# A change to a kernel

A Trainium2 kernel in raw Bass. Each change is traced through the code before it is run; then its result is given, and at the end why.

## The inputs

From the reference program:

~~~python
kernel_name = 'mk_sandwich_d1_jaxref_r4_e4b3e1'
~~~

The reference program's inputs, by name, type and shape:

~~~text
L0_attn_x: float32 [8, 512, 256]
L0_attn_W_qkv: float32 [768, 256]
L0_attn_W_o: float32 [256, 256]
L0_attn_W_LTM: float32 [16, 16, 16]
L0_attn_V_gs: float32 [16]
L0_attn_V_T0: float32 [16]
L0_attn_beta_tau: float32 [16]
L0_attn_beta_gm: float32 [16]
L0_attn_C_ch: float32 [16]
L0_attn_gamma: float32 [16]
L0_attn_alpha_ppd: float32 [1]
L0_attn_IC_threshold: float32 [1]
L0_ffn_W_fc: float32 [1024, 256]
L0_ffn_W_proj: float32 [256, 1024]
~~~

## The kernel

This version passes the check below. Parts that the changes do not touch are left out, as marked.

~~~python
from contextlib import ExitStack
import numpy as np
import concourse.bass as bass
from concourse import mybir
F32 = mybir.dt.float32
F32R = mybir.dt.float32r
ALU = mybir.AluOpType
ACT = mybir.ActivationFunctionType
AX = mybir.AxisListType
B, L, D, H, DK, F = 8, 512, 256, 16, 16, 1024
P = 128
KT = D // P
HALVES = KT
HH = H // HALVES
TILES = L // P
FT = F // P
GRP = 4
SLOTS = 16
HS = SLOTS // HALVES
NS = 4
NZ = 8
LN_EPS = 1e-5
STEPS, BETA, THRESHOLD = 5, 0.9, 1.0
def spike_count(y):
    mem, spikes = np.float32(0), 0
    for _ in range(STEPS):
        reset = np.float32(mem - np.float32(THRESHOLD) > 0)
        mem = np.float32(np.float32(BETA) * mem + y) - reset * np.float32(THRESHOLD)
        spikes += int(mem - np.float32(THRESHOLD) > 0)
    return spikes
def spike_drives():
    out = []
    for k in range(1, STEPS + 1):
        low, high = np.float32(0), np.float32(2)
        while np.nextafter(low, high, dtype=np.float32) < high:
            mid = np.float32((low + high) / 2)
            low, high = (mid, high) if spike_count(mid) < k else (low, mid)
        out.append(float(low))
    return out
DRIVES = spike_drives()
def step_features(s):
    j = s % HS
    first = j // 2 + 8 * (j % 2)
    return s // HS, (first, first + 4)
def build(nc, x, w_qkv, w_o, w_fc, w_proj, w_ltm, head_params, shared_params, ident, head_mask, pick, out):
    ctx = ExitStack()
    with ctx:
        def sb(name, shape, dt=F32):
            return ctx.enter_context(nc.sbuf_tensor(name, shape, dt))
        def ps(name, shape):
            return ctx.enter_context(nc.psum_tensor(name, shape, F32))
        def sem(name):
            return ctx.enter_context(nc.semaphore(name))
# ... lines 54 to 58 left out
        ident_sb = sb("ident_sb", [P, P])
# ... lines 60 to 68 left out
        rch = sb("rch", [P, HALVES])
        ret = sb("ret", [P, HALVES * DK])
        coef = sb("coef", [P, HALVES * DK])
        wblk = sb("wblk", [P, HALVES, DK, HH])
        summer = sb("summer", [P, HALVES, 4, GRP, 4 * HH])
        eps_sb = sb("eps_sb", [P, 2])
        held = sb("held", [P, 1])
        ksum = sb("ksum", [P, KT, H])
        stats = [sb(f"stats{i}", [P, TILES, 6]) for i in range(4)]
        moments = [sb(f"moments{i}", [P, TILES, 2]) for i in range(4)]
        dev = [sb(f"dev{i}", [P, TILES]) for i in range(4)]
        rdev = [sb(f"rdev{i}", [P, TILES]) for i in range(4)]
        nmr = [sb(f"nmr{i}", [P, TILES]) for i in range(4)]
# ... lines 82 to 88 left out
        krx = sb("krx", [P, TILES * HH, DK])
        kf = sb("kf", [P, HALVES, L])
        qf = sb("qf", [P, HALVES, L])
        vf = sb("vf", [P, L])
        vh = sb("vh", [P, HALVES, L], F32R)
        vl = sb("vl", [P, HALVES, L], F32R)
        hebb = sb("hebb", [P, 2, 2, L])
        state = sb("state", [P, NS, 2, L])
        prod = sb("prod", [P, NZ, 2, L])
        yt = sb("yt", [P, HALVES, L])
        oo = sb("oo", [P, TILES, D])
        x1 = sb("x1", [P, TILES, D])
        x1k = sb("x1k", [P, TILES, D])
        x1f = sb("x1f", [P, KT, L])
        x1t = sb("x1t", [P, 2, KT, L], F32R)
        hr = sb("hr", [P, 2, L])
        ht = sb("ht", [P, FT, L])
        yf = sb("yf", [P, TILES, D])
        spk = sb("spk", [P, TILES, D])
        raw = prod[:, :, :, :].rearrange("p z i l -> p (z i l)")
        wfc_raw = raw[:, 0:KT * F].rearrange("p (t n) -> p t n", t=KT)
        wqkv_raw = hebb[:, :, :, :].rearrange("p z i l -> p (z i l)")[:, 0:KT * 3 * D].rearrange(
            "p (t n) -> p t n", t=KT)
        p_rep = [ps(f"p_rep{i}", [P, 2, L]) for i in range(2)]
        p_y = ps("p_y", [P, L])
        p_a = ps("p_a", [P, L])
        p_c = [ps(f"p_c{i}", [P, L]) for i in range(2)]
        S = {name: sem(name) for name in """
# ... lines 117 to 119 left out
            k_proj k_sq k_var k_dev k_rdev k_spread k_scale k_done  v_proj v_done  q_proj q_done
            pick_in v_high v_low
            rep_done hebb_done state_done prod_done sum_done y_done
            o_proj o_done n2_stats n2_var n2_dev n2_step n2_done x1_done
            n3_stats n3_var n3_dev n3_step n3_done  x1_turned x1t_done x1t_high x1t_low
            up_done relu_done h_done down_done yf_done
            spike_step n4_stats n4_var n4_dev n4_step n4_done res_done""".split()}
        def at(value):
            return max(value, 0) if isinstance(value, int) else value
        def run(eng, iteration):
            iteration(0, True, False, False, True)
            iteration(1, True, True, False, True)
            iteration(2, True, True, True, True)
            with eng.Fori(3, B - 1) as g:
                iteration(g, True, True, True, True)
            iteration(B - 1, True, True, True, False)
            iteration(B, False, True, True, False)
            iteration(B + 1, False, False, True, False)
        def tokens(u):
            return slice(u * P, (u + 1) * P)
        def by_tile(a, b):
            return a[bass.ds(b * L, L), :].rearrange("(u p) d -> p u d", p=P)
        PASSES = ((0, 0), (0, 1), (1, 0))
        block = ctx.enter_context(nc.Block())
        @block.sync
        def _(sp):
            sp.dma_start(xa[:, :, :], by_tile(x, 0)).then_inc(S["x_in"], 16)
            sp.dma_start(ident_sb[:, :], ident).then_inc(S["tables_in"], 16)
            sp.dma_start(wqkv_raw, w_qkv.rearrange("(t p) n -> p t n", p=P)).then_inc(S["tables_in"], 16)
            sp.dma_start(mask_sb[:, :], head_mask).then_inc(S["tables_in"], 16)
            sp.dma_start(wt[:, :], w_ltm).then_inc(S["params_in"], 16)
            sp.dma_start(hp[:, :, :], head_params).then_inc(S["params_in"], 16)
            sp.dma_start(shp[:, :], shared_params).then_inc(S["params_in"], 16)
            sp.dma_start(wo_sb[:, :, :], w_o.rearrange("(t p) n -> p t n", p=P)).then_inc(S["weights_in"], 16)
            sp.dma_start(wfc_raw, w_fc.rearrange("(t p) n -> p t n", p=P)).then_inc(S["weights_in"], 16)
            sp.dma_start(wproj_sb[:, :, :], w_proj.rearrange("(t p) n -> p t n", p=P)).then_inc(S["weights_in"], 16)
            def load_x(b):
                sp.wait_ge(S["xt_turned"], at(KT * b))
                sp.dma_start(xa[:, :, :], by_tile(x, b)).then_inc(S["x_in"], 16)
            def iteration(g, now, before, two_before, after):
                if two_before:
                    sp.wait_ge(S["res_done"], at(g - 1))
                    sp.dma_start(by_tile(out, g - 2), x1k[:, :, :]).then_inc(S["out_done"], 16)
                if before:
                    if not two_before: sp.wait_ge(S["x1_done"], at(g))
                    sp.wait_ge(S["out_done"], at(16 * (g - 1)))
                    sp.dma_start(x1k[:, :, :], x1[:, :, :]).then_inc(S["keep_done"], 16)
                if now:
                    if not two_before: sp.wait_ge(S["n3_done"], at(TILES * g))
                    sp.wait_ge(S["keep_done"], at(16 * g))
                    sp.dma_start(x1[:, :, :], by_tile(x, g)).then_inc(S["again_in"], 16)
            load_x(1)
            for g in range(3):
                load_x(g + 2)
                iteration(g, True, g > 0, g > 1, True)
            with sp.Fori(3, B - 2) as g:
                load_x(g + 2)
                iteration(g, True, True, True, True)
            for g in range(B - 2, B + 2):
                iteration(g, g < B, g < B + 1, True, g < B - 1)
            sp.wait_ge(S["out_done"], at(16 * B))
        @block.tensor
        def _(pe):
            def turn_x(b, t):
                pe.wait_ge(S["k_done"], at(2 * b))
                pe.wait_ge(S["xt_done"], at(KT * b + t))
                pe.wait_ge(S["n1_done"], at(TILES * (b + 1)))
                for u in range(TILES):
                    last = pe.transpose(p_a[:, tokens(u)], xa[:, u, t * P:(t + 1) * P], ident_sb[:, :])
                last.then_inc(S["xt_turned"], 1)
            def project(b, first_col, done):
                for t in range(KT):
                    for i, j in PASSES:
                        last = pe.matmul(p_a[:, :], wqkv_s[:, i, t, first_col:first_col + P], xt[:, j, t, :],
                                         start=(t == i == j == 0), stop=(t == KT - 1 and i == 1))
                last.then_inc(S[done], 1)
            def project_k(b, half):
                pe.wait_ge(S["xt_low"], at(KT * (b + 1)))
                pe.wait_ge(S["k_done"], at(2 * b + half))
                project(b, D + half * P, "k_proj")
            def project_v(b, half):
                pe.wait_ge(S["k_dev"], at(2 * b + half + 1))
                project(b, 2 * D + half * P, "v_proj")
            def project_q(b, half):
                pe.wait_ge(S["v_done"], at(2 * b + half + 1))
                project(b, half * P, "q_proj")
            def key_variance(b, half):
                pe.wait_ge(S["k_sq"], at(2 * b + half + 1))
                for u in range(TILES):
                    last = pe.matmul(p_a[:, u * HH:(u + 1) * HH], ksq[:, u * P:(u + 1) * P], mean_sb[:, :],
                                     start=True, stop=True)
                last.then_inc(S["k_var"], 1)
            def key_scale(b, half):
                pe.wait_ge(S["k_spread"], at(2 * b + half + 1))
                pe.wait_ge(S["q_done"], at(2 * b + half + 1))
                for u in range(TILES):
                    scale = krx[:, u * HH:(u + 1) * HH, :].rearrange("p h e -> p (h e)")
                    last = pe.transpose(p_a[:, tokens(u)], scale, ident_sb[:, :])
                last.then_inc(S["k_scale"], 1)
            def replicate(b, s):
                half, features = step_features(s)
                pe.wait_ge(S["hebb_done"], at(SLOTS * b + s - 1))
                if s % HS == 0:
                    pe.wait_ge(S["v_low"], at(2 * b + half + 1))
                for i, d in enumerate(features):
                    pe.matmul(p_rep[s % 2][:, i, :], pick_sb[:, d, :], vh[:, half, :], start=True, stop=False)
                    last = pe.matmul(p_rep[s % 2][:, i, :], pick_sb[:, d, :], vl[:, half, :], start=False, stop=True)
                last.then_inc(S["rep_done"], 1)
            def sums(b, m):
                half, dl = m // 4, m % 4
                if dl == 0:
                    pe.wait_ge(S["y_done"], at(2 * b + half))
                    pe.wait_ge(S["q_done"], at(2 * b + half + 1))
                    pe.matmul(p_y[:, :], wblk[:, half, :, :].rearrange("p d h -> p (d h)"), qf[:, half, :],
                              start=True, stop=False, skip_group_check=True)
                pe.wait_ge(S["prod_done"], at(SLOTS * b + 2 * m + 2))
                for grp in range(GRP):
                    s = 2 * m + grp // 2
# ... lines 238 to 241 left out
            def project_out(b, t):
                pe.wait_ge(S["relu_done"], at(FT * b - 1 + t))
                pe.wait_ge(S["y_done"], at(2 * (b + 1)))
                for i in range(2):
                    for half in range(HALVES):
                        last = pe.matmul(p_c[(t + 1) % 2][:, i * D:(i + 1) * D], yt[:, half, tokens(2 * t + i)],
                                         wo_sb[:, half, :], start=(half == 0), stop=(half == HALVES - 1))
                last.then_inc(S["o_proj"], 1)
            def down(b, u, part, next_too):
                if part == 0:
                    if u < 2:
                        if u == 0: pe.wait_ge(S["h_done"], at(FT * (b + 1)))
                        if next_too: pe.wait_ge(S["o_done"], at(2 * (b + 1) + u + 1))
                    else:
                        pe.wait_ge(S["yf_done"], at(TILES * b + u - 1))
                for f in range(part * FT // 2, (part + 1) * FT // 2):
                    last = pe.matmul(p_c[(u + 1) % 2][:, 0:D], ht[:, f, tokens(u)], wproj_sb[:, f, :],
                                     start=(f == 0), stop=(f == FT - 1))
                if part == 1:
                    last.then_inc(S["down_done"], 1)
            def turn_x1(b, t):
                pe.wait_ge(S["n3_done"], at(TILES * (b + 1)))
                pe.wait_ge(S["o_done"], at(2 * (b + 1)))
                pe.wait_ge(S["yf_done"], at(TILES * (b - 1) + 3 + t))
                for u in range(TILES):
                    last = pe.transpose(p_c[(t + 1) % 2][:, tokens(u)], oo[:, u, t * P:(t + 1) * P], ident_sb[:, :])
                last.then_inc(S["x1_turned"], 1)
            def up(b, f):
                pe.wait_ge(S["x1t_low"], at(KT * (b + 1)))
                pe.wait_ge(S["relu_done"], at(FT * b + f - 1))
                for t in range(KT):
                    for i, j in PASSES:
                        last = pe.matmul(p_c[(f + 1) % 2][:, :], wfc_s[:, i, t, f * P:(f + 1) * P], x1t[:, j, t, :],
                                         start=(t == i == j == 0), stop=(t == KT - 1 and i == 1))
                last.then_inc(S["up_done"], 1)
            pe.wait_ge(S["tables_in"], 48)
            turn_x(0, 0)
# ... lines 279 to 290 left out
            def iteration(g, now, before, two_before, after):
                b, b1, b2 = g + 1, g - 1, g - 2
                for s in range(SLOTS):
                    if now and s < SLOTS - 1: replicate(g, s + 1)
                    if before and s in (0, 2): sums(b1, 6 + s // 2)
                    if now and s >= 4 and s % 2 == 0: sums(g, (s - 4) // 2)
                    if two_before and s == 1: up(b2, 4)
                    if now:
                        if s == 0: project_k(g, 1)
                        if s == 1: key_variance(g, 1)
                        if s == 2: project_v(g, 1)
                        if s == 3: project_q(g, 1)
                    if two_before:
                        if s == 0: up(b2, 3)
                        if s == 1: up(b2, 5)
                        if s in (2, 3): up(b2, 4 + s)
                    if before and s in (4, 5): project_out(b1, s - 4)
                    if now and s == 5: key_scale(g, 1)
                    if two_before:
                        if s in (5, 6): down(b2, 0, s - 5, before)
                        if s in (6, 7): down(b2, 1, s - 6, before)
                        if 8 <= s < 12: down(b2, s // 2 - 2, s % 2, before)
                    if before and s == 12:
                        turn_x1(b1, 0)
                        turn_x1(b1, 1)
                    if after:
                        if s in (7, 8): turn_x(b, s - 7)
                        if s == 10: project_k(b, 0)
                        if s == 11: key_variance(b, 0)
                        if s == 12: project_v(b, 0)
                        if s == 13: project_q(b, 0)
                        if s == 14: key_scale(b, 0)
                    if before:
                        if s == 14: up(b1, 0)
                        if s == 15:
                            up(b1, 1)
                            up(b1, 2)
                    if after and s == SLOTS - 1: replicate(b, 0)
            run(pe, iteration)
        @block.scalar
        def _(act):
            act.wait_ge(S["setup_ready"], 1)
            nc.scalar.activation(zt[:, :], absv[:, :], ACT.Exp, scale=-1.0).then_inc(S["setup_exp"], 1)
            act.wait_ge(S["setup_ready"], 2)
            nc.scalar.activation(ret[:, :], goc[:, :], ACT.Exp, scale=-1.0)
            nc.scalar.activation(signm[:, :], marg[:, :], ACT.Tanh).then_inc(S["setup_exp"], 1)
            def deviation(n, b):
                act.wait_ge(S[f"n{n}_var"], at(b + 1))
                eps = eps_sb[:, 1:2] if n == 4 else eps_sb[:, 0:1]
                nc.scalar.activation(dev[n - 1][:, :], moments[n - 1][:, :, 1], ACT.Sqrt, bias=eps).then_inc(S[f"n{n}_dev"], 1)
            def norm(n, b, src, dst, used, count):
                act.wait_ge(S[f"n{n}_step"], at(2 * (b + 1)))
                act.wait_ge(S[used], at(count))
                for u in range(TILES):
                    nc.scalar.activation(dst[:, u, :], src[:, u, :], ACT.Identity, scale=rdev[n - 1][:, u:u + 1],
                                         bias=nmr[n - 1][:, u:u + 1]).then_inc(S[f"n{n}_done"], 1)
            def copy(src, dst, ready, count, done):
                act.wait_ge(S[ready], at(count))
                nc.scalar.copy(dst, src).then_inc(S[done], 1)
            def norm1(b):
                norm(1, b, xa, xa, "x_in", 16 * (b + 1))
            def copy_xt(b, t):
                act.wait_ge(S["xt_low"], at(KT * (b - 1) + t + 1))
                copy(p_a[:, :], xf[:, t, :], "xt_turned", KT * b + t + 1, "xt_done")
                copy(xf[:, t, :], xt[:, 0, t, :], "xt_done", KT * b + t + 1, "xt_high")
            def square_k(b, half):
                act.wait_ge(S["k_proj"], at(2 * b + half + 1))
                act.wait_ge(S["k_done"], at(2 * b + half))
                nc.scalar.copy(kc[:, :], p_a[:, :])
                nc.scalar.activation(ksq[:, :], p_a[:, :], ACT.Square).then_inc(S["k_sq"], 1)
            def key_deviation(b, half):
                act.wait_ge(S["k_var"], at(2 * b + half + 1))
                nc.scalar.activation(kdev[:, :], p_a[:, 0:TILES * HH], ACT.Sqrt, bias=eps_sb[:, 0:1]).then_inc(
                    S["k_dev"], 1)
            def spread_k(b, half):
                act.wait_ge(S["k_rdev"], at(2 * b + half + 1))
                act.wait_ge(S["k_scale"], at(2 * b + half))
                nc.scalar.copy(krx[:, :, :], krd[:, :].unsqueeze(2).broadcast_to([P, TILES * HH, DK])).then_inc(
                    S["k_spread"], 1)
            def copy_v(b, half):
                act.wait_ge(S["v_low"], at(2 * b + half))
                copy(p_a[:, :], vf[:, :], "v_proj", 2 * b + half + 1, "v_done")
                copy(vf[:, :], vh[:, half, :], "v_done", 2 * b + half + 1, "v_high")
            def copy_q(b, half):
                act.wait_ge(S["prod_done"], at(SLOTS * (b - 1) + HS * (half + 1)))
                copy(p_a[:, :], qf[:, half, :], "q_proj", 2 * b + half + 1, "q_done")
            def copy_y(b, half):
                act.wait_ge(S["o_proj"], at(2 * b))
                copy(p_y[:, :], yt[:, half, :], "sum_done", HS * b + 4 * (half + 1), "y_done")
            def copy_o(b, t):
                act.wait_ge(S["x1_turned"], at(KT * b))
                copy(p_c[(t + 1) % 2][:, :], oo[:, 2 * t:2 * t + 2, :].rearrange("p u d -> p (u d)"), "o_proj",
                     2 * b + t + 1, "o_done")
            def copy_x1t(b, t):
                act.wait_ge(S["x1t_low"], at(KT * (b - 1) + t + 1))
                copy(p_c[(t + 1) % 2][:, :], x1f[:, t, :], "x1_turned", KT * b + t + 1, "x1t_done")
                copy(x1f[:, t, :], x1t[:, 0, t, :], "x1t_done", KT * b + t + 1, "x1t_high")
            def hidden(b, f):
                act.wait_ge(S["up_done"], at(FT * b + f + 1))
                act.wait_ge(S["h_done"], at(FT * b + f - 1))
                nc.scalar.activation(hr[:, f % 2, :], p_c[(f + 1) % 2][:, :], ACT.Relu).then_inc(S["relu_done"], 1)
                act.wait_ge(S["relu_done"], at(FT * b + f + 1))
                nc.scalar.activation(ht[:, f, :], hr[:, f % 2, :], ACT.Square).then_inc(S["h_done"], 1)
            def copy_yf(b, u):
                act.wait_ge(S["n4_step"], at(2 * b))
                copy(p_c[(u + 1) % 2][:, 0:D], yf[:, u, :], "down_done", TILES * b + u + 1, "yf_done")
            deviation(1, 0)
            norm1(0)
            act.wait_ge(S["centred"], KT)
            nc.scalar.copy(wqkv_s[:, 0, :, :], wqkv_raw).then_inc(S["qkv_high"], 1)
            copy_xt(0, 0)
            copy_xt(0, 1)
            square_k(0, 0)
# ... lines 404 to 406 left out
            spread_k(0, 0)
            act.wait_ge(S["weights_in"], 48)
            nc.scalar.copy(wfc_s[:, 0, :, :], wfc_raw).then_inc(S["wide_high"], 1)
            def iteration(g, now, before, two_before, after):
                b, b1, b2 = g + 1, g - 1, g - 2
                for s in range(SLOTS):
                    if now and s == 0: square_k(g, 1)
                    if two_before and s == 0: hidden(b2, 3)
                    if two_before and s == 1: hidden(b2, 4)
                    if now and s == 1: key_deviation(g, 1)
                    if two_before and s == 1: hidden(b2, 5)
                    if now and s == 2: copy_v(g, 1)
                    if before and s == 3: copy_y(b1, 1)
                    if now and s == 3: copy_q(g, 1)
                    if now and s == 4: spread_k(g, 1)
                    if two_before and s in (2, 3): hidden(b2, 4 + s)
                    if after and s == 3: deviation(1, b)
                    if before and s in (4, 5): copy_o(b1, s - 4)
                    if after and s == 5: norm1(b)
                    if before and s == 6: deviation(2, b1)
                    if two_before and s == 6: copy_yf(b2, 0)
                    if before and s == 7: norm(2, b1, oo, oo, "x1_done", b1)
                    if two_before and s in (7, 9, 11): copy_yf(b2, (s - 5) // 2)
                    if after and s in (7, 8): copy_xt(b, s - 7)
                    if before and s == 10: deviation(3, b1)
                    if after and s == 10: square_k(b, 0)
                    if now and s == 11: copy_y(g, 0)
                    if after and s == 11: key_deviation(b, 0)
                    if before and s == 11: norm(3, b1, x1, oo, "x1_done", b1 + 1)
                    if before and s == 12:
                        copy_x1t(b1, 0)
                        copy_x1t(b1, 1)
                    if after and s == 12: copy_v(b, 0)
                    if after and s == 13: copy_q(b, 0)
                    if after and s == 14: spread_k(b, 0)
                    if before and s == 14: hidden(b1, 0)
                    if before and s == 15:
                        hidden(b1, 1)
                        hidden(b1, 2)
                    if two_before and s == 15:
                        deviation(4, b2)
                        norm(4, b2, spk, spk, "res_done", b2)
            run(act, iteration)
        @block.vector
        def _(dve):
            v = nc.vector
            steps = [0]
            def step(ins):
                steps[0] += 1
                ins.then_inc(S["setup_step"], 1)
                dve.wait_ge(S["setup_step"], steps[0])
            def statistics(n, b, src, ready, count):
                dve.wait_ge(S[ready], at(count))
                dve.wait_ge(S[f"n{n}_var"], at(b))
                for u in range(TILES):
                    last = v.bn_stats(stats[n - 1][:, u, :], src[:, u, :])
                last.then_inc(S[f"n{n}_stats"], 1)
                dve.wait_ge(S[f"n{n}_stats"], at(b + 1))
                dve.wait_ge(S[f"n{n}_step"], at(2 * b))
                v.memset(held[:, :], 0.0)
                for u in range(TILES):
                    last = v.bn_aggr(moments[n - 1][:, u, :], stats[n - 1][:, u, :])
                last.then_inc(S[f"n{n}_var"], 1)
            def scales(n, b):
                dve.wait_ge(S[f"n{n}_dev"], at(b + 1))
                dve.wait_ge(S[f"n{n}_done"], at(TILES * b))
                v.reciprocal(rdev[n - 1][:, :], dev[n - 1][:, :]).then_inc(S[f"n{n}_step"], 1)
                dve.wait_ge(S[f"n{n}_step"], at(2 * b + 1))
                for u in range(TILES):
                    last = v.tensor_scalar(nmr[n - 1][:, u:u + 1], moments[n - 1][:, u, 0:1], rdev[n - 1][:, u:u + 1],
                                           -1.0, ALU.mult, ALU.mult)
                last.then_inc(S[f"n{n}_step"], 1)
            def key_reciprocal(b, half):
                dve.wait_ge(S["k_dev"], at(2 * b + half + 1))
                dve.wait_ge(S["k_spread"], at(2 * b + half))
                v.reciprocal(krd[:, :], kdev[:, :]).then_inc(S["k_rdev"], 1)
            def norm_k(b, half):
                dve.wait_ge(S["k_scale"], at(2 * b + half + 1))
                dve.wait_ge(S["hebb_done"], at(SLOTS * (b - 1) + HS * (half + 1)))
                v.tensor_tensor(kf[:, half, :], p_a[:, :], kc[:, :], ALU.mult).then_inc(S["k_done"], 1)
            def hebbian(b, s):
                dve.wait_ge(S["rep_done"], at(SLOTS * b + s + 1))
                dve.wait_ge(S["state_done"], at(2 * (SLOTS * b + s - 1)))
                if s % HS == 0:
                    dve.wait_ge(S["k_done"], at(2 * b + s // HS + 1))
                key = kf[:, s // HS, :].unsqueeze(1).broadcast_to([P, 2, L])
                v.tensor_tensor(hebb[:, s % 2, :, :], p_rep[s % 2][:, :, :], key, ALU.mult).then_inc(
                    S["hebb_done"], 1)
            def states(b, s):
                half, features = step_features(s)
                dve.wait_ge(S["hebb_done"], at(SLOTS * b + s + 1))
                dve.wait_ge(S["prod_done"], at(SLOTS * b + s + 1 - NS))
                for i, d in enumerate(features):
                    r = half * DK + d
                    v.tensor_tensor_scan(state[:, s % NS, i, :], ret[:, r:r + 1].broadcast_to([P, L]),
                                         hebb[:, s % 2, i, :], 0.0, ALU.mult, ALU.add).then_inc(S["state_done"], 1)
            def spikes(b, pair, j):
                two = slice(2 * pair, 2 * pair + 2)
                if j == 0:
                    dve.wait_ge(S["yf_done"], at(TILES * b + 2 * (pair + 1)))
                    dve.wait_ge(S["res_done"], at(b))
                    v.tensor_scalar(spk[:, two, :], yf[:, two, :], DRIVES[0], None, ALU.is_gt).then_inc(
                        S["spike_step"], 1)
                else:
                    dve.wait_ge(S["spike_step"], at(2 * STEPS * b + STEPS * pair + j))
                    v.scalar_tensor_tensor(spk[:, two, :], yf[:, two, :], DRIVES[j], spk[:, two, :], ALU.is_gt,
                                           ALU.add).then_inc(S["spike_step"], 1)
            v.memset(eps_sb[:, 0:1], LN_EPS)
            v.memset(eps_sb[:, 1:2], LN_EPS * STEPS ** 2)
            step(v.memset(summer[:, :, :, :, :], 0.0))
            statistics(1, 0, xa, "x_in", 16)
            dve.wait_ge(S["params_in"], 48)
            step(v.tensor_tensor(gvt[:, :], hp[:, 0, :], hp[:, 1, :], ALU.subtract))
            for half in range(HALVES):
                hs = slice(half * DK, (half + 1) * DK)
# ... lines 522 to 524 left out
            v.tensor_tensor(absv[:, :], absv[:, :], vn[:, :], ALU.max).then_inc(S["setup_ready"], 1)
            dve.wait_ge(S["setup_exp"], 1)
            step(v.tensor_scalar(t0[:, :], zt[:, :], 2.0, None, ALU.add))
            step(v.reciprocal(t0[:, :], t0[:, :]))
# ... lines 529 to 541 left out
                last = v.tensor_scalar(marg[:, hs], t0[:, hs], shp[:, 1:2], shp[:, 0:1], ALU.subtract, ALU.mult)
            last.then_inc(S["setup_ready"], 1)
            scales(1, 0)
            dve.wait_ge(S["tables_in"], 48)
            kw = wqkv_raw[:, :, D:2 * D].rearrange("p t (h e) -> p t h e", e=DK)
            v.tensor_scalar(mean_sb[:, :], mask_sb[:, :], 1.0 / DK, None, ALU.mult)
            for t in range(KT):
                last = v.tensor_reduce(ksum[:, t, :], kw[:, t, :, :], AX.X, ALU.add)
            step(last)
            step(v.tensor_scalar(ksum[:, :, :], ksum[:, :, :], 1.0 / DK, None, ALU.mult))
            for t in range(KT):
                v.tensor_tensor(kw[:, t, :, :], kw[:, t, :, :], ksum[:, t, :].unsqueeze(2).broadcast_to([P, H, DK]),
                                ALU.subtract).then_inc(S["centred"], 1)
            dve.wait_ge(S["qkv_high"], 1)
            v.tensor_tensor(wqkv_s[:, 1, :, :], wqkv_raw, wqkv_s[:, 0, :, :].bitcast(F32), ALU.subtract).then_inc(
                S["qkv_low"], 1)
            step(v.tensor_scalar(t1[:, :], zt[:, :], 1.0, None, ALU.add))
# ... lines 559 to 561 left out
            for half in range(HALVES):
                hs = slice(half * DK, (half + 1) * DK)
                step(v.scalar_tensor_tensor(t0[:, hs], sp_v[:, hs], hp[:, 3, half:half + 1], t1[:, hs], ALU.mult,
                                            ALU.mult))
            dve.wait_ge(S["setup_exp"], 2)
            for half in range(HALVES):
                hs = slice(half * DK, (half + 1) * DK)
# ... lines 569 to 582 left out
            last.then_inc(S["tables_done"], 1)
            dve.wait_ge(S["tables_done"], 1)
            def iteration(g, now, before, two_before, after):
                b, b1, b2 = g + 1, g - 1, g - 2
                for s in range(SLOTS):
                    ends = (g, s - 1) if s > 0 else (b1, SLOTS - 1)
                    if now: hebbian(g, s)
                    if now if s > 0 else before: states(*ends)
                    if after and s == 2: statistics(1, b, xa, "x_in", 16 * (b + 1))
                    if now and s == 3: key_reciprocal(g, 1)
                    if after and s == 4: scales(1, b)
                    if before and s == 6: statistics(2, b1, oo, "o_done", 2 * (b1 + 1))
                    if now and s == 6: norm_k(g, 1)
                    if before and s == 7: scales(2, b1)
                    if two_before and s in (9, 13):
                        for j in (0, 1, 2): spikes(b2, s // 12, j)
                    if before and s == 10: statistics(3, b1, x1, "x1_done", b1 + 1)
                    if before and s == 11: scales(3, b1)
                    if two_before and s in (11, 14):
                        for j in (3, 4): spikes(b2, s // 12, j)
                    if after and s == 13: key_reciprocal(b, 0)
                    if two_before and s == 15: statistics(4, b2, spk, "spike_step", 2 * STEPS * (b2 + 1))
                    if after and s == 15: norm_k(b, 0)
                    if two_before and s == 15: scales(4, b2)
            run(dve, iteration)
        @block.gpsimd
        def _(pool):
            p = nc.gpsimd
            def read(b, s):
                pool.wait_ge(S["state_done"], at(2 * (SLOTS * b + s + 1)))
                pool.wait_ge(S["sum_done"], at(HS * b + s // 2 - 1))
                if s % HS == 0:
                    pool.wait_ge(S["q_done"], at(2 * b + s // HS + 1))
                p.tensor_tensor(prod[:, s % NZ, :, :], state[:, s % NS, :, :],
                                qf[:, s // HS, :].unsqueeze(1).broadcast_to([P, 2, L]), ALU.mult).then_inc(
                    S["prod_done"], 1)
            def add_attention(b):
                pool.wait_ge(S["n2_done"], at(TILES * (b + 1)))
                pool.wait_ge(S["again_in"], at(16 * (b + 1)))
                p.tensor_tensor(x1[:, :, :], x1[:, :, :], oo[:, :, :], ALU.add).then_inc(S["x1_done"], 1)
            def add_feed_forward(b):
                pool.wait_ge(S["n4_done"], at(TILES * (b + 1)))
                pool.wait_ge(S["keep_done"], at(16 * (b + 1)))
                p.tensor_tensor(x1k[:, :, :], x1k[:, :, :], spk[:, :, :], ALU.add).then_inc(S["res_done"], 1)
            def rest(value, high, low, ready, count, done):
                pool.wait_ge(S[ready], at(count))
                p.tensor_tensor(low, value, high.bitcast(F32), ALU.subtract).then_inc(S[done], 1)
            def low_x(b, t):
                rest(xf[:, t, :], xt[:, 0, t, :], xt[:, 1, t, :], "xt_high", KT * b + t + 1, "xt_low")
            def low_x1(b, t):
                rest(x1f[:, t, :], x1t[:, 0, t, :], x1t[:, 1, t, :], "x1t_high", KT * b + t + 1, "x1t_low")
            def low_v(b, half):
                rest(vf[:, :], vh[:, half, :], vl[:, half, :], "v_high", 2 * b + half + 1, "v_low")
            p.dma_start(pick_sb[:, :, :], pick).then_inc(S["pick_in"], 16)
            low_x(0, 0)
            low_x(0, 1)
            low_v(0, 0)
            rest(wfc_raw, wfc_s[:, 0, :, :], wfc_s[:, 1, :, :], "wide_high", 1, "wide_low")
            pool.wait_ge(S["wide_low"], 1)
            def iteration(g, now, before, two_before, after):
                b, b1, b2 = g + 1, g - 1, g - 2
                for s in range(SLOTS):
                    if s > 0 and now: read(g, s - 1)
                    if s == 0 and before: read(b1, SLOTS - 1)
                    if now and s == 4: low_v(g, 1)
                    if before and s == 8: add_attention(b1)
                    if after and s in (8, 9): low_x(b, s - 8)
                    if before and s == 13:
                        low_x1(b1, 0)
                        low_x1(b1, 1)
                    if after and s == 14: low_v(b, 0)
                    if two_before and s == 15: add_feed_forward(b2)
            run(pool, iteration)
def constants():
    ident = np.eye(P, dtype=np.float32)
    head_of = np.arange(P) // DK
    head_mask = (head_of[:, None] == np.arange(HH)[None, :]).astype(np.float32)
    pick = np.zeros((P, DK, P), np.float32)
    for d in range(DK):
        pick[d * HH + head_of, d, np.arange(P)] = 1.0
    return ident, head_mask, pick
def kernel(**inputs):
# ... lines 665 to 668 left out
    def by_value_feature(w):
        return w.reshape(HALVES, HH, DK, -1).transpose(0, 2, 1, 3).reshape(D, -1)
# ... lines 671 to 686 left out
    for name, value in given.items():
        value = np.ascontiguousarray(value)
        arrays[f"in_{name}"] = value
        args.append(nc.dram_tensor(f"in_{name}", value.shape, _mybir.dt.from_np(value.dtype),
                                   kind="ExternalInput").ap())
    out = nc.dram_tensor("out", (B * L, D), _mybir.dt.float32, kind="ExternalOutput").ap()
# ... lines 693 to 696 left out
~~~

## The check

Each version is built for the chip and then run in the instruction-level simulator with its race detector on. The run must end, and the outputs must be finite and agree with the reference within bounds. A version can fail by a data race, a semaphore race, a deadlock, NaN or inf, wrong values, a read of memory that it has not written, or a refusal by the build. The simulator fills memory that was never written with NaN and refuses most reads of bytes that still belong to an earlier tile. The race detector takes semaphore waits and drains, with what follows from them, as order. Queue order serves between TensorE's matmuls and transposes, except in the row-tile case below; on another engine it does not order a compute instruction's write after an earlier compute instruction's read, whatever the distance. It also counts as data races, when nothing orders them, two engines on one PSUM bank and 32-partition quadrant, reads included; two matmuls from different row tiles of one tiling mode into one bank and quadrant; and two Pool instructions in which different Q7 cores both read or both write the same 16 partitions, the cores being counted from each operand's start partition. A wait on an engine's compute instruction covers its earlier compute instructions. Most reads of SBUF or PSUM bytes last written under another tensor's name are refused, padding included.

## Change 1, to the kernel above

~~~diff
--- before.py
+++ after.py
@@ -4,6 +4,7 @@
 from concourse import mybir
 F32 = mybir.dt.float32
 F32R = mybir.dt.float32r
+BF16 = mybir.dt.bfloat16
 ALU = mybir.AluOpType
 ACT = mybir.ActivationFunctionType
 AX = mybir.AxisListType
@@ -18,7 +19,7 @@
 SLOTS = 16
 HS = SLOTS // HALVES
 NS = 4
-NZ = 8
+NZ = 4
 LN_EPS = 1e-5
 STEPS, BETA, THRESHOLD = 5, 0.9, 1.0
 def spike_count(y):
@@ -38,6 +39,7 @@
         out.append(float(low))
     return out
 DRIVES = spike_drives()
+BELOW_ONE = float(np.nextafter(np.float32(1), np.float32(0)))
 def step_features(s):
     j = s % HS
     first = j // 2 + 8 * (j % 2)
@@ -72,7 +74,6 @@
         wblk = sb("wblk", [P, HALVES, DK, HH])
         summer = sb("summer", [P, HALVES, 4, GRP, 4 * HH])
         eps_sb = sb("eps_sb", [P, 2])
-        held = sb("held", [P, 1])
         ksum = sb("ksum", [P, KT, H])
         stats = [sb(f"stats{i}", [P, TILES, 6]) for i in range(4)]
         moments = [sb(f"moments{i}", [P, TILES, 2]) for i in range(4)]
@@ -92,7 +93,6 @@
         vf = sb("vf", [P, L])
         vh = sb("vh", [P, HALVES, L], F32R)
         vl = sb("vl", [P, HALVES, L], F32R)
-        hebb = sb("hebb", [P, 2, 2, L])
         state = sb("state", [P, NS, 2, L])
         prod = sb("prod", [P, NZ, 2, L])
         yt = sb("yt", [P, HALVES, L])
@@ -105,9 +105,12 @@
         ht = sb("ht", [P, FT, L])
         yf = sb("yf", [P, TILES, D])
         spk = sb("spk", [P, TILES, D])
+        sign = sb("sign", [P, 2, STEPS, 2, D], BF16)
+        drive_sb = sb("drive_sb", [P, STEPS])
+        ident_b = sb("ident_b", [P, P], BF16)
         raw = prod[:, :, :, :].rearrange("p z i l -> p (z i l)")
         wfc_raw = raw[:, 0:KT * F].rearrange("p (t n) -> p t n", t=KT)
-        wqkv_raw = hebb[:, :, :, :].rearrange("p z i l -> p (z i l)")[:, 0:KT * 3 * D].rearrange(
+        wqkv_raw = state[:, :, :, :].rearrange("p z i l -> p (z i l)")[:, 0:KT * 3 * D].rearrange(
             "p (t n) -> p t n", t=KT)
         p_rep = [ps(f"p_rep{i}", [P, 2, L]) for i in range(2)]
         p_y = ps("p_y", [P, L])
@@ -123,14 +126,14 @@
             o_proj o_done n2_stats n2_var n2_dev n2_step n2_done x1_done
             n3_stats n3_var n3_dev n3_step n3_done  x1_turned x1t_done x1t_high x1t_low
             up_done relu_done h_done down_done yf_done
-            spike_step n4_stats n4_var n4_dev n4_step n4_done res_done""".split()}
+            sign_done count_done spk_done n4_stats n4_var n4_dev n4_step n4_done res_done""".split()}
         def at(value):
             return max(value, 0) if isinstance(value, int) else value
-        def run(eng, iteration):
+        def run(iteration):
             iteration(0, True, False, False, True)
             iteration(1, True, True, False, True)
             iteration(2, True, True, True, True)
-            with eng.Fori(3, B - 1) as g:
+            for g in range(3, B - 1):
                 iteration(g, True, True, True, True)
             iteration(B - 1, True, True, True, False)
             iteration(B, False, True, True, False)
@@ -138,7 +141,7 @@
         def tokens(u):
             return slice(u * P, (u + 1) * P)
         def by_tile(a, b):
-            return a[bass.ds(b * L, L), :].rearrange("(u p) d -> p u d", p=P)
+            return a[b * L:(b + 1) * L, :].rearrange("(u p) d -> p u d", p=P)
         PASSES = ((0, 0), (0, 1), (1, 0))
         block = ctx.enter_context(nc.Block())
         @block.sync
@@ -172,7 +175,7 @@
             for g in range(3):
                 load_x(g + 2)
                 iteration(g, True, g > 0, g > 1, True)
-            with sp.Fori(3, B - 2) as g:
+            for g in range(3, B - 2):
                 load_x(g + 2)
                 iteration(g, True, True, True, True)
             for g in range(B - 2, B + 2):
@@ -218,10 +221,10 @@
                 last.then_inc(S["k_scale"], 1)
             def replicate(b, s):
                 half, features = step_features(s)
-                pe.wait_ge(S["hebb_done"], at(SLOTS * b + s - 1))
                 if s % HS == 0:
                     pe.wait_ge(S["v_low"], at(2 * b + half + 1))
                 for i, d in enumerate(features):
+                    pe.wait_ge(S["state_done"], at(2 * (SLOTS * b + s - 2) + i + 1))
                     pe.matmul(p_rep[s % 2][:, i, :], pick_sb[:, d, :], vh[:, half, :], start=True, stop=False)
                     last = pe.matmul(p_rep[s % 2][:, i, :], pick_sb[:, d, :], vl[:, half, :], start=False, stop=True)
                 last.then_inc(S["rep_done"], 1)
@@ -259,6 +262,13 @@
                                      start=(f == 0), stop=(f == FT - 1))
                 if part == 1:
                     last.then_inc(S["down_done"], 1)
+            def count_spikes(b, pair, next_too):
+                pe.wait_ge(S["sign_done"], at(2 * b + pair + 1))
+                if next_too: pe.wait_ge(S["x1t_done"], at(KT * (b + 1) + pair + 1))
+                for j in range(STEPS):
+                    last = pe.matmul(p_c[(pair + 1) % 2][:, :], ident_b[:, :], sign[:, pair, j, :, :],
+                                     start=(j == 0), stop=(j == STEPS - 1))
+                last.then_inc(S["count_done"], 1)
             def turn_x1(b, t):
                 pe.wait_ge(S["n3_done"], at(TILES * (b + 1)))
                 pe.wait_ge(S["o_done"], at(2 * (b + 1)))
@@ -269,6 +279,7 @@
             def up(b, f):
                 pe.wait_ge(S["x1t_low"], at(KT * (b + 1)))
                 pe.wait_ge(S["relu_done"], at(FT * b + f - 1))
+                if f < 2: pe.wait_ge(S["spk_done"], at(2 * (b - 1) + f + 1))
                 for t in range(KT):
                     for i, j in PASSES:
                         last = pe.matmul(p_c[(f + 1) % 2][:, :], wfc_s[:, i, t, f * P:(f + 1) * P], x1t[:, j, t, :],
@@ -313,6 +324,9 @@
                     if before and s == 12:
                         turn_x1(b1, 0)
                         turn_x1(b1, 1)
+                    if two_before and s == 13:
+                        count_spikes(b2, 0, before)
+                        count_spikes(b2, 1, before)
                     if after:
                         if s in (7, 8): turn_x(b, s - 7)
                         if s == 10: project_k(b, 0)
@@ -326,7 +340,7 @@
                             up(b1, 1)
                             up(b1, 2)
                     if after and s == SLOTS - 1: replicate(b, 0)
-            run(pe, iteration)
+            run(iteration)
         @block.scalar
         def _(act):
             act.wait_ge(S["setup_ready"], 1)
@@ -392,8 +406,19 @@
                 act.wait_ge(S["relu_done"], at(FT * b + f + 1))
                 nc.scalar.activation(ht[:, f, :], hr[:, f % 2, :], ACT.Square).then_inc(S["h_done"], 1)
             def copy_yf(b, u):
-                act.wait_ge(S["n4_step"], at(2 * b))
+                act.wait_ge(S["sign_done"], at(2 * (b - 1) + u // 2 + 1))
                 copy(p_c[(u + 1) % 2][:, 0:D], yf[:, u, :], "down_done", TILES * b + u + 1, "yf_done")
+            def signs(b, pair):
+                act.wait_ge(S["yf_done"], at(TILES * b + 2 * (pair + 1)))
+                act.wait_ge(S["count_done"], at(2 * (b - 1) + pair + 1))
+                for j in range(STEPS):
+                    last = nc.scalar.activation(sign[:, pair, j, :, :], yf[:, 2 * pair:2 * pair + 2, :], ACT.Sign,
+                                                bias=drive_sb[:, j:j + 1], scale=BELOW_ONE)
+                last.then_inc(S["sign_done"], 1)
+            def copy_count(b, pair):
+                act.wait_ge(S["res_done"], at(b))
+                copy(p_c[(pair + 1) % 2][:, :], spk[:, 2 * pair:2 * pair + 2, :].rearrange("p u d -> p (u d)"),
+                     "count_done", 2 * b + pair + 1, "spk_done")
             deviation(1, 0)
             norm1(0)
             act.wait_ge(S["centred"], KT)
@@ -427,6 +452,8 @@
                     if two_before and s == 6: copy_yf(b2, 0)
                     if before and s == 7: norm(2, b1, oo, oo, "x1_done", b1)
                     if two_before and s in (7, 9, 11): copy_yf(b2, (s - 5) // 2)
+                    if two_before and s == 9: signs(b2, 0)
+                    if two_before and s == 13: signs(b2, 1)
                     if after and s in (7, 8): copy_xt(b, s - 7)
                     if before and s == 10: deviation(3, b1)
                     if after and s == 10: square_k(b, 0)
@@ -438,6 +465,9 @@
                         copy_x1t(b1, 1)
                     if after and s == 12: copy_v(b, 0)
                     if after and s == 13: copy_q(b, 0)
+                    if two_before and s == 13:
+                        copy_count(b2, 0)
+                        copy_count(b2, 1)
                     if after and s == 14: spread_k(b, 0)
                     if before and s == 14: hidden(b1, 0)
                     if before and s == 15:
@@ -446,7 +476,7 @@
                     if two_before and s == 15:
                         deviation(4, b2)
                         norm(4, b2, spk, spk, "res_done", b2)
-            run(act, iteration)
+            run(iteration)
         @block.vector
         def _(dve):
             v = nc.vector
@@ -463,7 +493,6 @@
                 last.then_inc(S[f"n{n}_stats"], 1)
                 dve.wait_ge(S[f"n{n}_stats"], at(b + 1))
                 dve.wait_ge(S[f"n{n}_step"], at(2 * b))
-                v.memset(held[:, :], 0.0)
                 for u in range(TILES):
                     last = v.bn_aggr(moments[n - 1][:, u, :], stats[n - 1][:, u, :])
                 last.then_inc(S[f"n{n}_var"], 1)
@@ -486,33 +515,23 @@
                 v.tensor_tensor(kf[:, half, :], p_a[:, :], kc[:, :], ALU.mult).then_inc(S["k_done"], 1)
             def hebbian(b, s):
                 dve.wait_ge(S["rep_done"], at(SLOTS * b + s + 1))
-                dve.wait_ge(S["state_done"], at(2 * (SLOTS * b + s - 1)))
                 if s % HS == 0:
                     dve.wait_ge(S["k_done"], at(2 * b + s // HS + 1))
                 key = kf[:, s // HS, :].unsqueeze(1).broadcast_to([P, 2, L])
-                v.tensor_tensor(hebb[:, s % 2, :, :], p_rep[s % 2][:, :, :], key, ALU.mult).then_inc(
+                v.tensor_tensor(p_rep[s % 2][:, :, :], p_rep[s % 2][:, :, :], key, ALU.mult).then_inc(
                     S["hebb_done"], 1)
-            def states(b, s):
+            def scan(b, s, i):
                 half, features = step_features(s)
-                dve.wait_ge(S["hebb_done"], at(SLOTS * b + s + 1))
-                dve.wait_ge(S["prod_done"], at(SLOTS * b + s + 1 - NS))
-                for i, d in enumerate(features):
-                    r = half * DK + d
-                    v.tensor_tensor_scan(state[:, s % NS, i, :], ret[:, r:r + 1].broadcast_to([P, L]),
-                                         hebb[:, s % 2, i, :], 0.0, ALU.mult, ALU.add).then_inc(S["state_done"], 1)
-            def spikes(b, pair, j):
-                two = slice(2 * pair, 2 * pair + 2)
-                if j == 0:
-                    dve.wait_ge(S["yf_done"], at(TILES * b + 2 * (pair + 1)))
-                    dve.wait_ge(S["res_done"], at(b))
-                    v.tensor_scalar(spk[:, two, :], yf[:, two, :], DRIVES[0], None, ALU.is_gt).then_inc(
-                        S["spike_step"], 1)
-                else:
-                    dve.wait_ge(S["spike_step"], at(2 * STEPS * b + STEPS * pair + j))
-                    v.scalar_tensor_tensor(spk[:, two, :], yf[:, two, :], DRIVES[j], spk[:, two, :], ALU.is_gt,
-                                           ALU.add).then_inc(S["spike_step"], 1)
+                r = half * DK + features[i]
+                if i == 0:
+                    dve.wait_ge(S["hebb_done"], at(SLOTS * b + s + 1))
+                    dve.wait_ge(S["prod_done"], at(SLOTS * b + s + 1 - NS))
+                v.tensor_tensor_scan(state[:, s % NS, i, :], ret[:, r:r + 1].broadcast_to([P, L]),
+                                     p_rep[s % 2][:, i, :], 0.0, ALU.mult, ALU.add).then_inc(S["state_done"], 1)
             v.memset(eps_sb[:, 0:1], LN_EPS)
-            v.memset(eps_sb[:, 1:2], LN_EPS * STEPS ** 2)
+            v.memset(eps_sb[:, 1:2], LN_EPS * (2 * STEPS) ** 2)
+            for j in range(STEPS):
+                v.memset(drive_sb[:, j:j + 1], -DRIVES[j])
             step(v.memset(summer[:, :, :, :, :], 0.0))
             statistics(1, 0, xa, "x_in", 16)
             dve.wait_ge(S["params_in"], 48)
@@ -545,6 +564,7 @@
             dve.wait_ge(S["tables_in"], 48)
             kw = wqkv_raw[:, :, D:2 * D].rearrange("p t (h e) -> p t h e", e=DK)
             v.tensor_scalar(mean_sb[:, :], mask_sb[:, :], 1.0 / DK, None, ALU.mult)
+            v.tensor_copy(ident_b[:, :], ident_sb[:, :])
             for t in range(KT):
                 last = v.tensor_reduce(ksum[:, t, :], kw[:, t, :, :], AX.X, ALU.add)
             step(last)
@@ -587,24 +607,21 @@
                 for s in range(SLOTS):
                     ends = (g, s - 1) if s > 0 else (b1, SLOTS - 1)
                     if now: hebbian(g, s)
-                    if now if s > 0 else before: states(*ends)
+                    if now if s > 0 else before: scan(*ends, 1)
+                    if now: scan(g, s, 0)
                     if after and s == 2: statistics(1, b, xa, "x_in", 16 * (b + 1))
                     if now and s == 3: key_reciprocal(g, 1)
                     if after and s == 4: scales(1, b)
                     if before and s == 6: statistics(2, b1, oo, "o_done", 2 * (b1 + 1))
                     if now and s == 6: norm_k(g, 1)
                     if before and s == 7: scales(2, b1)
-                    if two_before and s in (9, 13):
-                        for j in (0, 1, 2): spikes(b2, s // 12, j)
                     if before and s == 10: statistics(3, b1, x1, "x1_done", b1 + 1)
                     if before and s == 11: scales(3, b1)
-                    if two_before and s in (11, 14):
-                        for j in (3, 4): spikes(b2, s // 12, j)
                     if after and s == 13: key_reciprocal(b, 0)
-                    if two_before and s == 15: statistics(4, b2, spk, "spike_step", 2 * STEPS * (b2 + 1))
+                    if two_before and s == 15: statistics(4, b2, spk, "spk_done", 2 * (b2 + 1))
                     if after and s == 15: norm_k(b, 0)
                     if two_before and s == 15: scales(4, b2)
-            run(dve, iteration)
+            run(iteration)
         @block.gpsimd
         def _(pool):
             p = nc.gpsimd
@@ -652,7 +669,7 @@
                         low_x1(b1, 1)
                     if after and s == 14: low_v(b, 0)
                     if two_before and s == 15: add_feed_forward(b2)
-            run(pool, iteration)
+            run(iteration)
 def constants():
     ident = np.eye(P, dtype=np.float32)
     head_of = np.arange(P) // DK
~~~

### Trace

1. The hunks, in order.
- `BF16`, `BELOW_ONE` added; `NZ` 8 to 4 (`prod` slots).
- `held` and `hebb` removed; `sign`, `drive_sb`, `ident_b` added; `wqkv_raw` now aliases `state`.
- `spike_step` replaced by `sign_done`, `count_done`, `spk_done`; `Fori` loops unrolled; `by_tile` uses a plain slice.
- `replicate` waits on `state_done` per bank instead of `hebb_done`.
- `count_spikes` added on `p_c` at s=13; `up` waits on `spk_done`.
- ScalarE: `copy_yf` wait changed; `signs`, `copy_count` added.
- VectorE: the `held` memset removed from `statistics`; `hebbian` writes `p_rep` in place; `states` split into `scan`; `spikes` removed; eps scaled; `drive_sb` and `ident_b` written; `statistics(4)` waits on `spk_done`.

2. `state_done` counting. With n = 16b+s, VectorE issues hebbian(n), scan(n-1,1), scan(n,0). The increments run scan(0,0)=1, scan(0,1)=2, scan(1,0)=3, so scan(n,i) gives 2n+i+1. `replicate` waits `2 * (SLOTS * b + s - 2) + i + 1`, which is scan(n-2,i), the last reader of bank i of `p_rep[s % 2]`. That scan follows hebbian(n-2) by the `hebb_done` wait, so both banks are free. For n=1 the counts clamp to 0 and `p_rep[1]` is fresh. Deadlock? replicate(n+1) needs scan(n-1,1), issued right after hebbian(n), which needs rep_done n+1 and, at s=0 and s=8, `k_done`. At the end, scan(127,1) is issued at g=8, s=0. No cycle within this chain.

3. In-place `hebbian`: one PSUM tensor input, `kf` from SBUF, fp32 PSUM output over two banks as the read already was. The Trainium skill, "PSUM — Partial Sum Buffer", allows one PSUM tensor input and 4-byte writes; both hold, also for `scan` (`ret` in SBUF). The next matmul has `start=True`. scan(n-1,1) reads hebbian(n-1)'s output, covered by `hebb_done` ≥ n in scan(n-1,0). The write over scan(n-2,·)'s bank is ordered through `rep_done`.

4. `state` slots. scan(n,0) waits `prod_done` ≥ n-3, read(n-4), the last reader of slot n%4, both halves. `read` waits `state_done` ≥ 2n+2, which is scan(n,1). The alias needs 2·768 = 1536 floats of 4096. ScalarE's read is covered by `qkv_high`; the VectorE `qkv_low` read precedes `tables_done`, waited on before the loop. Same tensor name throughout.

5. `NZ = 4`. `wfc_raw` needs 2048 floats of 4·2·512 = 4096. read(n) overwrites the slot of step n-4, consumed by sums group (n-4)//2 = n//2-2, complete at `sum_done` = n//2-1. The wait `HS * b + s // 2 - 1` is exactly that. At n=16: count 7, sums(0,6), steps 12 and 13, slots 0 and 1. The slot index inside `sums` lies in lines left out.

6. `p_c` order per trip. Bank index 1, from the first `down` to `up` f=0: down u=0, u=2, turn_x1 t=0, count pair 0, up f=0. Index 0, from `down` u=1 to `up` f=1: u=1, u=3, t=1, pair 1, f=1. At g=2, count_spikes(0,0) waits `x1t_done` ≥ 3, which is copy_x1t(1,0). At g=9 `next_too` is false; `sign_done` ≥ 15 follows `yf_done` ≥ 30 only, so copy_yf(7,2), count 31, on the same bank must be examined. Sequence on ScalarE: copy_yf(7,1) at s=7, copy_yf(7,2) at s=9, then signs(7,0) at s=9. The `sign_done` increment sits on a later ScalarE compute instruction than copy_yf(7,2), and the check says a wait on an engine's compute instruction covers its earlier compute instructions. Pair 1 waits `sign_done` ≥ 16, after `yf_done` ≥ 32. Both closed. up(1,0) waits `spk_done` ≥ 1, copy_count(0,0); up(0,·) clamps to 0.

7. Later writers of `p_c` after copy_count: up f=2 follows relu of f=0, behind `spk_done`. At g=8, up(7,0) waits `spk_done` ≥ 13, copy_count(6,0), issued at s=13 of that trip. turn_x1(b1) waits `yf_done` ≥ 4·b2+3+t, unchanged.

8. Cycle test at s=13. TensorE: count(b2,0), count(b2,1), project_q. ScalarE: signs(b2,1), copy_q, copy_count. count(b2,1) needs signs(b2,1), which needs `yf_done` from s=11 and the previous trip's count. copy_q then needs project_q, issued after the counts, whose `v_done` comes from s=12. copy_count waits `res_done` ≥ b2, from Pool s=15 of the previous trip. `x1t_done` comes from ScalarE s=12. All forward.

9. `yf`, `sign`, `spk`. copy_yf(b,u) waits `sign_done` ≥ 2(b-1)+u//2+1, the signs that read that pair. `signs` waits `count_done` for the matmuls that read `sign`. copy_count overwrites `spk` after `res_done` ≥ b, which follows `n4_done`, and that follows the `bn_stats` read. `norm(4)` follows `n4_step`, behind `spk_done`.

10. First reads. `drive_sb` is written before `step(v.memset(summer...))` and before `setup_ready`, which ScalarE waits on. `ident_b` is written after `tables_in` ≥ 48 and before the `centred` increments; ScalarE waits `centred`, later raises `sign_done`, which TensorE waits on. Both matmul operands are bf16, the moving size is 2·256 = 512. Space per partition: minus 8 KiB `hebb`, minus 16 KiB `prod`, plus 10 KiB `sign`; it shrinks.

11. Values. The sum of five signs is 2·count−5; normalisation removes the shift, and a doubled scale needs eps times 4: `(2 * STEPS) ** 2`. `BELOW_ONE` moves each threshold by about one unit in the last place, with ±1 exact in bf16. The Trainium skill, "ScalarE: Activation LUTs", gives sign a 1-ULP budget. An exact zero or flip would be a rare element.

12. The removed `v.memset(held[:, :], 0.0)`. It carried no semaphore; `n_stats` and `n_step` waits remain before `bn_aggr`, so no data order leaves with it. It did reach the engine between the waits and the first `bn_aggr`. It could not hold anything under the model in the Trainium skill, "VectorE: DVE Perf Modes": every operand starts in quadrant 0, and no instruction has two SBUF inputs in different quadrants. With Python loops both waits are constants; `bn_aggr` reads `stats` after `n_stats` ≥ b+1 and overwrites `moments` after `n_step` ≥ 2b, which also covers ScalarE's `deviation` read through `n_dev`.

13. Removed waits. hebbian's `state_done` wait is replaced by the chain in step 3. `norm_k` waits `hebb_done` for `kf` readers, unchanged counts. The old `n4_step` wait in `copy_yf` guarded VectorE reads of `yf` that are gone. `replicate` no longer waits `hebb_done`; `vh`/`vl` overwrites: copy_v(g,1) at s=2 must follow replicate(g-1,15); its `v_proj` wait is on a later TensorE instruction, and low_v follows `v_high`.

14. Semaphore races. `sign_done`, `count_done`, `spk_done`, `state_done` each have one incrementing engine in fixed order. Largest count is 256 for `state_done`, as before.

15. Weighing. No printed line leaves an unordered pair, a cycle or an unwritten read. The riskiest new access is count_spikes(7,0) writing `p_c[1]` without the `x1t_done` wait, closed by `pe.wait_ge(S["sign_done"], ...)` since copy_yf(7,2) precedes signs(7,0). Residual risk lies in the left-out lines of `sums` and setup, and in spike flips at thresholds. The version is expected to pass.

Verdict before the run: it passes the check (chance of passing: 72 in 100).

### Result

The version passed the check. It also gave the right result on a Trainium2 chip.

## Why change 1 passed

A near version deadlocked:

~~~text
DeadlockException: Deadlock detected!
simulate(): machine quiescent with 16 timeline(s) still parked — deadlock:
  Core 0: PE is stuck at I-3058 (Matmult, kernel.py:269): x1t_done (Sem160) is 16 and must be >= 17. Everything found on this core that adds to it has run; ACT I-4337 (TensorCopy, kernel.py:363) is the last in program order.
  Core 0: PL is stuck at I-6608 (EventSemaphore, just before kernel.py:643): n4_done (Sem175) is 28 and must be >= 32. ACT I-4437 (Activation, kernel.py:359) would add 1, but comes 5 instructions after I-4429, where ACT is stuck; 3 more instructions would add to it.
[cut]
~~~

From that version to this one:

~~~diff
--- before.py
+++ after.py
@@ -263,7 +263,7 @@
                 if part == 1:
                     last.then_inc(S["down_done"], 1)
-            def count_spikes(b, pair):
+            def count_spikes(b, pair, next_too):
                 pe.wait_ge(S["sign_done"], at(2 * b + pair + 1))
-                pe.wait_ge(S["x1t_done"], at(KT * (b + 1) + pair + 1))
+                if next_too: pe.wait_ge(S["x1t_done"], at(KT * (b + 1) + pair + 1))
                 for j in range(STEPS):
                     last = pe.matmul(p_c[(pair + 1) % 2][:, :], ident_b[:, :], sign[:, pair, j, :, :],
@@ -326,6 +326,6 @@
                         turn_x1(b1, 1)
                     if two_before and s == 13:
-                        count_spikes(b2, 0)
-                        count_spikes(b2, 1)
+                        count_spikes(b2, 0, before)
+                        count_spikes(b2, 1, before)
                     if after:
                         if s in (7, 8): turn_x(b, s - 7)
~~~

The rule comes from the code: a wait can only name a count that some issued instruction will add. `x1t_done` is raised by `copy_x1t(b1, ·)`, issued only under `before`. That flag holds for g=1 to 8, two increments each, so the semaphore ends at 16. The near version waited `KT * (b + 1) + pair + 1` in every `count_spikes`. At g=9, b2=7, pair 0, this is 2·8+0+1 = 17, which matches the message: I-3058 parked with `x1t_done` at 16 and needing 17, all adders already run. The Pool stall follows: `add_feed_forward(7)` needs `n4_done` ≥ 32, it stands at 28, and ScalarE is stuck at I-4429, likely `copy_count(7, 0)` waiting on `count_done`.

The passing version guards the wait with `if next_too:` and passes `before`. At g=8 the largest counts are 15 and 16, both reachable. At g=9 no `turn_x1` writes `p_c`, so the last readers of the banks are the `copy_yf` copies. `sign_done` ≥ 15 covers copy_yf(7,2), issued earlier on ScalarE than signs(7,0), by the check's rule that a wait on an engine's compute instruction covers its earlier compute instructions. `sign_done` ≥ 16 follows `yf_done` ≥ 32. A wait for 17 would also never be met on a chip (not run).

The trace in hindsight. Step 6 decided it: it found `next_too` false at g=9 and closed the bank through `sign_done`, though it did not say that the unguarded wait would ask 17 of a maximum 16. Step 14 holds: `state_done` reaches 2·128 = 256 in both kernels, and the other printed counts, such as `out_done` at 128, are smaller. Steps 4 and 5 leaned on left-out lines (`tables_done` setup, the slot index in `sums`). The result settles those doubts and the threshold flips of step 11 for these inputs.

To carry over. When a wait on a neighbouring batch's semaphore is added to a stage of a software-pipelined loop, compute its count on the last drain trip against the total that the producer's flag allows. Where the wait is dropped on that trip, find the other wait that still orders the PSUM bank after its last reader.
